# A change to a kernel

A Trainium2 kernel in raw Bass. Each change is traced through the code before it is run; then its result is given, and at the end why.

## The inputs

From the reference program:

~~~python
kernel_name = 'mk_adj_preln_d1_adj_r2_890202'
_drawn_inputs = setup_inputs
def setup_inputs(seed: int=0):
    np.random.seed(seed)
    _w = jnp.asarray
    def _rec_inputs():
        import jax
        import jax.numpy as jnp
        _gk = jax.random.key(seed)
        x = -0.0005207 + 1.001 * jax.random.normal(jax.random.fold_in(_gk, 1), (8192, 128), jnp.float32)
        _a = jax.random.bernoulli(jax.random.fold_in(_gk, 2), 0.000976562, (8192, 8192))
        _a = jnp.logical_or(_a, jnp.swapaxes(_a, -1, -2))
        _a = jnp.logical_or(_a, jnp.eye(8192, dtype=bool))
        _af = _a.astype(jnp.float32)
        _af = _af * jax.random.uniform(jax.random.fold_in(_gk, 3), (8192, 8192), jnp.float32, 0.05, 1)
        adj = _af
        return (x, adj)
    x, adj = _rec_inputs()
    def _L0_gnn_setup():
        import jax, jax.numpy as jnp
        import numpy as np
        N = 8192
        IN_DIM = 128
        OUT_DIM = 128
        def _message(X, A, W):
            deg = jnp.sum(A, axis=1, keepdims=True)
            A_norm = A / jnp.where(deg > 0, deg, 1.0)
            return A_norm @ X @ W
        key = jax.random.key(seed)
        k1, k2, k3, k4 = jax.random.split(key, 4)
        X = jax.random.normal(k1, (N, IN_DIM), dtype=jnp.float32)
        A = jax.random.uniform(k2, (N, N), dtype=jnp.float32)
        W_in = jax.random.normal(k3, (IN_DIM, OUT_DIM), dtype=jnp.float32) / np.sqrt(IN_DIM)
        W_out = jax.random.normal(k4, (IN_DIM, OUT_DIM), dtype=jnp.float32) / np.sqrt(IN_DIM)
        return {'X': X, 'A': A, 'W_in': W_in, 'W_out': W_out}
    _L0_gnn_all = _L0_gnn_setup()
    _L0_gnn_in = {k: v for k, v in _L0_gnn_all.items() if k in ('W_in', 'W_out')}
    del _L0_gnn_all
    return {'x': x, 'adj': adj, 'L0_gnn_W_in': _L0_gnn_in['W_in'], 'L0_gnn_W_out': _L0_gnn_in['W_out']}
def setup_inputs(seed=0):
    import zlib
    import numpy as np
    out = dict(_drawn_inputs(seed))
    spreads = {}
    factors = {}
    for name, (base, spread) in spreads.items():
        noise = np.random.default_rng([zlib.crc32(name.encode()), seed]).standard_normal(out[name].shape)
        drawn = base * np.exp(spread * noise) if base else spread * noise
        out[name] = jnp.asarray(drawn.astype(out[name].dtype))
    for name, factor in factors.items():
        out[name] = (out[name] * factor).astype(out[name].dtype)
    return out
~~~

## The kernel

This version passes the check below. Lines that stand in the diff are not repeated here, as marked.

~~~python
from contextlib import ExitStack
# ... lines 2 to 7 stand in the diff
    F32R = mybir.dt.float32r
    ALU = mybir.AluOpType
    ACT = mybir.ActivationFunctionType
    AX = mybir.AxisListType
    N, D = x.shape
    Q = 4
# ... lines 14 to 28 stand in the diff
            return ctx.enter_context(nc.sbuf_tensor(name, shape, dt))
        def pb(name):
# ... lines 31 to 37 stand in the diff
        w_in_sb = sb("w_in_sb", [P, D])
        w_out_sb = sb("w_out_sb", [P, D])
# ... lines 40 to 52 stand in the diff
        var_eps = sb("var_eps", [P, TILES])
        std = sb("std", [P, TILES])
        rstd = sb("rstd", [P, TILES])
        tmp = sb("tmp", [P, Q])
        tmp2 = sb("tmp2", [P, Q])
# ... lines 58 to 70 stand in the diff
        chunk_var = sem("chunk_var")
        chunk_std = sem("chunk_std")
        chunk_norm = sem("chunk_norm")
        chunk_hi = sem("chunk_hi")
# ... lines 75 to 82 stand in the diff
        col_used = sem("col_used")
        acc2_added = sem("acc2_added")
        out1_copied = sem("out1_copied")
        proj_ready = sem("proj_ready")
# ... lines 87 to 122 stand in the diff
            pool.wait_ge(ident_zeroed, 1)
# ... lines 124 to 268 stand in the diff
                dve.wait_ge(h_step, H_STEPS * c + 2 * Q)
                nc.vector.tensor_scalar(var_eps[:, tiles], mean_var[:, tiles, 1], LN_EPS, None,
                                        ALU.add).then_inc(chunk_var, 1)
            def chunk_normalise(c):
                tiles = slice(Q * c, Q * c + Q)
                dve.wait_ge(chunk_std, c + 1)
                steps = N_STEPS * c
                nc.vector.reciprocal(rstd[:, tiles], std[:, tiles]).then_inc(norm_step, 1)
                dve.wait_ge(norm_step, steps + 1)
                nc.vector.tensor_tensor(tmp[:, :], rstd[:, tiles], rstd[:, tiles], ALU.mult).then_inc(norm_step, 1)
                dve.wait_ge(norm_step, steps + 2)
                nc.vector.tensor_tensor(tmp2[:, :], tmp[:, :], var_eps[:, tiles], ALU.mult).then_inc(norm_step, 1)
                dve.wait_ge(norm_step, steps + 3)
                nc.vector.tensor_scalar(tmp[:, :], tmp2[:, :], -0.5, 1.5, ALU.mult, ALU.add).then_inc(norm_step, 1)
                dve.wait_ge(norm_step, steps + 4)
# ... lines 284 to 290 stand in the diff
                tiles = slice(Q * c, Q * c + Q)
                dve.wait_ge(chunk_hi, c + 1)
# ... lines 293 to 300 stand in the diff
                                        ALU.add).then_inc(acc2_added, 1)
            def guard(deg, step, count):
                nc.vector.tensor_scalar(tmp[:, :], deg, 0.0, None, ALU.max).then_inc(step, 1)
                dve.wait_ge(step, count + 1)
                nc.vector.scalar_tensor_tensor(tmp2[:, :], deg, 0.0, tmp[:, :], ALU.is_le, ALU.add).then_inc(step, 1)
                dve.wait_ge(step, count + 2)
                nc.vector.reciprocal(rdeg[:, :], tmp2[:, :]).then_inc(step, 1)
                dve.wait_ge(step, count + 3)
# ... lines 309 to 366 stand in the diff
            add_out2(LAST, BLOCKS - 1)
            finish_chunk(BLOCKS - 2, LAST + BLOCKS - 2)
            finish_rows(LAST, LAST + BLOCKS - 1)
            finish_chunk(BLOCKS - 1, LAST + BLOCKS)
def kernel(**inputs):
    import numpy as _np
    import concourse.bacc as _bacc
    from concourse import mybir as _mybir
    from concourse.bass_utils import run_bass_kernel_spmd as _run
    nc = _bacc.Bacc("TRN2", target_bir_lowering=False, num_devices=1)
    arrays, args = {}, []
    for name in ("x", "adj", "L0_gnn_W_in", "L0_gnn_W_out"):
        a = _np.ascontiguousarray(inputs[name])
        arrays[f"in_{name}"] = a
        args.append(nc.dram_tensor(f"in_{name}", a.shape, _mybir.dt.from_np(a.dtype), kind="ExternalInput").ap())
    shape = inputs["x"].shape
    args.append(nc.dram_tensor("out_0", shape, _mybir.dt.float32, kind="ExternalOutput").ap())
    gnn_layer_kernel(nc, *args)
    r = _run(nc, [arrays], core_ids=[0])
    return r.results[0]["out_0"]
~~~

## The check

Each version is built for the chip and then run in the instruction-level simulator with its race detector on. The run must end, and the outputs must be finite and agree with the reference within bounds. A version can fail by a data race, a semaphore race, a deadlock, NaN or inf, wrong values, a read of memory that it has not written, or a refusal by the build. The simulator fills memory that was never written with NaN and refuses most reads of bytes that still belong to an earlier tile.

## Change 1, to the kernel above

~~~diff
--- before.py
+++ after.py
@@ -2,6 +2,7 @@
 import concourse.bass as bass
 from concourse import mybir
 P = 128
+S = 32
 LN_EPS = 1e-5
 def gnn_layer_kernel(nc: bass.Bass, x: bass.AP, adj: bass.AP, w_in: bass.AP, w_out: bass.AP, out: bass.AP):
     F32 = mybir.dt.float32
@@ -14,15 +15,23 @@
     BW = Q * P
     PANELS = N // BW
     BLOCKS = N // BW
+    PAIRS = BLOCKS // 2
     TILES = N // P
-    UP = Q * BLOCKS
-    RAW = 4
+    UNITS = Q * BLOCKS
+    HALF = UNITS // 2
+    PAIR = 2 * Q
+    BUFS = 2
     RING = 4
     AHEAD = 2
-    assert D == P and PANELS == BLOCKS and BLOCKS % RAW == 0 and UP % RING == 0
-    x_tiles = x.rearrange("(t p) d -> p t d", p=P)
-    out_tiles = out.rearrange("(t p) d -> p t d", p=P)
-    adj_panels = adj.rearrange("(n q p) c -> n p q c", q=Q, p=P)
+    LAST = PANELS - 1
+    H_STEPS = 2 * Q
+    N_STEPS = 5
+    assert D == P and PANELS == BLOCKS and PAIRS % BUFS == 0 and UNITS % RING == 0
+    x_chunks = x.rearrange("(k p c) d -> k p (c d)", p=P, c=Q)
+    out_chunks = out.rearrange("(k p c) d -> k p (c d)", p=P, c=Q)
+    adj_panels = adj.rearrange("(n p c) j -> n p c j", p=P, c=Q)
+    adj_squares = adj.rearrange("(n i r) j -> n r i j", i=BW // S, r=S)
+    y_dram = nc.dram_tensor("y_rows", [PANELS, P, Q * D], F32, kind="Internal").ap()
     ctx = ExitStack()
     with ctx:
         def sb(name, shape, dt=F32):
@@ -31,7 +40,6 @@
             return ctx.enter_context(nc.psum_tensor(name, [P, BW], F32))
         def sem(name):
             return ctx.enter_context(nc.semaphore(name))
-        xy = sb("xy", [P, TILES, D])
         h_hi = sb("h_hi", [P, TILES, D], F32R)
         h_lo = sb("h_lo", [P, TILES, D], F32R)
         acc2 = sb("acc2", [P, N])
@@ -40,13 +48,18 @@
         ident = sb("ident", [P, P])
         colsum = sb("colsum", [P, TILES, PANELS])
         rowsum = sb("rowsum", [P, Q, BLOCKS])
-        raw = sb("raw", [P, RAW, Q, BW])
+        even = sb("even", [P, BUFS, Q, BW])
+        odd = sb("odd", [P, BUFS, Q, BW])
+        squares = sb("squares", [P, BUFS, BW // S, P])
+        col_t = sb("col_t", [P, 2, BW])
         row_hi = sb("row_hi", [P, RING, BW], F32R)
         row_lo = sb("row_lo", [P, RING, BW], F32R)
         col_hi = sb("col_hi", [P, RING, BW], F32R)
         col_lo = sb("col_lo", [P, RING, BW], F32R)
         hp_hi = sb("hp_hi", [P, Q, D], F32R)
         hp_lo = sb("hp_lo", [P, Q, D], F32R)
+        chunk = sb("chunk", [P, 2, Q, D])
+        rows = sb("rows", [P, Q, D])
         out1_sb = sb("out1_sb", [P, BW])
         stats = sb("stats", [P, Q, 6])
         mean_var = sb("mean_var", [P, TILES, 2])
@@ -58,13 +71,20 @@
         row_deg = sb("row_deg", [P, Q])
         col_deg = sb("col_deg", [P, Q])
         rdeg = sb("rdeg", [P, Q])
-        tr = [pb(f"tr{i}") for i in range(RING)]
+        norm = out1_sb[:, :].rearrange("p (q d) -> p q d", q=Q)
+        tr = [pb("tr0"), pb("tr1")]
         out2 = [pb("out2a"), pb("out2b")]
         out1 = pb("out1")
         proj = pb("proj")
-        x_loaded = [sem(f"x_loaded{c}") for c in range(BLOCKS)]
+        x_loaded = [sem("x_loaded0"), sem("x_loaded1")]
         w_loaded = sem("w_loaded")
-        raw_loaded = [sem(f"raw_loaded{r}") for r in range(RAW)]
+        even_loaded = [sem("even_loaded0"), sem("even_loaded1")]
+        odd_loaded = [sem("odd_loaded0"), sem("odd_loaded1")]
+        squares_loaded = [sem("squares_loaded0"), sem("squares_loaded1")]
+        rows_loaded = sem("rows_loaded")
+        y_stored = sem("y_stored")
+        y_loaded = [sem("y_loaded0"), sem("y_loaded1")]
+        out_stored = [sem("out_stored0"), sem("out_stored1")]
         ident_zeroed = sem("ident_zeroed")
         ident_ready = sem("ident_ready")
         acc2_zeroed = sem("acc2_zeroed")
@@ -75,8 +95,10 @@
         chunk_h = sem("chunk_h")
         hp_copied = sem("hp_copied")
         transposed = sem("transposed")
+        col_t_done = sem("col_t_done")
         row_hi_done = sem("row_hi_done")
-        row_lo_done = sem("row_lo_done")
+        row_lo_dve = sem("row_lo_dve")
+        row_lo_pool = sem("row_lo_pool")
         col_hi_done = sem("col_hi_done")
         col_lo_done = sem("col_lo_done")
         row_used = sem("row_used")
@@ -87,36 +109,47 @@
         proj_used = sem("proj_used")
         rowsum_read = sem("rowsum_read")
         h_step, norm_step, row_step, col_step = sem("h_step"), sem("norm_step"), sem("row_step"), sem("col_step")
-        out_stored = sem("out_stored")
-        norm = out1_sb[:, :].rearrange("p (q d) -> p q d", q=Q)
         block = ctx.enter_context(nc.Block())
         def wait(eng, semaphore, value):
             if not isinstance(value, int) or value > 0:
                 eng.wait_ge(semaphore, value)
-        LAST = PANELS - 1
-        H_STEPS = 2 * Q
-        N_STEPS = 5
+        def first_panel(p):
+            return isinstance(p, int) and p == 0
+        def on_pool(p, k):
+            return first_panel(p) or k % 2 == 1
+        def row_lo_count(p, k):
+            if first_panel(p):
+                return k + 1
+            return HALF * (p + 1 if on_pool(p, k) else p - 1) + k // 2 + 1
+        def loads_of_slot(p, m):
+            return PAIRS // BUFS * p + m // BUFS + 1
+        def row_tile(k):
+            source = even if k % PAIR < Q else odd
+            return source[:, k // PAIR % BUFS, k % Q, :]
+        def col_tile(k):
+            return 2 * (k // PAIR) + k % 2, k % PAIR // 2
+        def tile_columns(cols, c):
+            return cols.rearrange("p (i c) -> p c i", c=Q)[:, c]
         @block.sync
         def _(sp):
-            def load_x(c):
-                sp.dma_start(xy[:, Q * c:Q * c + Q, :], x_tiles[:, Q * c:Q * c + Q, :]).then_inc(x_loaded[c], 16)
-            def load_blocks(p):
-                for b in range(BLOCKS):
-                    wait(sp, transposed, UP * p + Q * (b - RAW + 1))
-                    wait(sp, row_lo_done, UP * p + Q * (b - RAW + 1))
-                    if isinstance(p, int) and p == 0 and b + 2 < BLOCKS:
-                        load_x(b + 2)
-                    src = adj_panels[p] if isinstance(p, int) else adj_panels[bass.ds(p, 1)].rearrange("a p q c -> (a p) q c")
-                    sp.dma_start(raw[:, b % RAW], src[:, :, BW * b:BW * b + BW]).then_inc(raw_loaded[b % RAW], 16)
-            load_x(0)
-            load_x(1)
-            load_blocks(0)
+            def load_pairs(p):
+                for m in range(PAIRS):
+                    slot = m % BUFS
+                    before = UNITS * p + PAIR * (m - BUFS)
+                    col = 2 * m * BW
+                    wait(sp, col_used, before + Q + 1)
+                    sp.dma_start(even[:, slot], adj_panels[p][:, :, col:col + BW]).then_inc(even_loaded[slot], 16)
+                    wait(sp, col_used, before + PAIR - 1)
+                    for a in range(Q):
+                        quad = col + BW + P * a
+                        sp.dma_start(squares[S * a:S * a + S, slot], adj_squares[p][:, :, quad:quad + P]
+                                     ).then_inc(squares_loaded[slot], 16)
+                    wait(sp, col_used, before + PAIR)
+                    sp.dma_start(odd[:, slot], adj_panels[p][:, :, col + BW:col + 2 * BW]
+                                 ).then_inc(odd_loaded[slot], 16)
+            load_pairs(0)
             with sp.Fori(1, PANELS) as p:
-                load_blocks(p)
-            for c in range(BLOCKS):
-                sp.wait_ge(proj_used, LAST + c + 1 if c < BLOCKS - 1 else PANELS + BLOCKS)
-                sp.dma_start(out_tiles[:, Q * c:Q * c + Q, :], xy[:, Q * c:Q * c + Q, :]).then_inc(out_stored, 16)
-            sp.wait_ge(out_stored, 16 * BLOCKS)
+                load_pairs(p)
         @block.gpsimd
         def _(pool):
             nc.gpsimd.memset(ident[:, :], 0.0).then_inc(ident_zeroed, 1)
@@ -124,145 +157,202 @@
             nc.gpsimd.affine_select(out=ident[:, :], in_=ident[:, :], compare_op=ALU.not_equal, fill=1.0, base=0,
                                     pattern=[[-1, P]], channel_multiplier=1).then_inc(ident_ready, 1)
             nc.gpsimd.memset(acc2[:, :], 0.0).then_inc(acc2_zeroed, 1)
-            def copy_panel_h(p):
-                for q in range(Q):
-                    wait(pool, row_used, UP * (p - 1) + UP - Q + q + 1)
-                    pool.wait_ge(chunk_h, p + 1)
-                    nc.gpsimd.tensor_copy(hp_hi[:, q:q + 1, :], h_hi[:, bass.ds(Q * p + q, 1), :]).then_inc(hp_copied, 1)
-                    nc.gpsimd.tensor_copy(hp_lo[:, q:q + 1, :], h_lo[:, bass.ds(Q * p + q, 1), :]).then_inc(hp_copied, 1)
-            copy_panel_h(0)
+            def split_units(p):
+                for k in range(UNITS):
+                    if on_pool(p, k):
+                        pool.wait_ge(row_hi_done, UNITS * p + k + 1)
+                        nc.gpsimd.tensor_tensor(row_lo[:, k % RING, :], row_tile(k),
+                                                row_hi[:, k % RING, :].bitcast(F32), ALU.subtract
+                                                ).then_inc(row_lo_pool, 1)
+            split_units(0)
             with pool.Fori(1, PANELS) as p:
-                copy_panel_h(p)
+                split_units(p)
         @block.tensor
         def _(pe):
-            def transpose(q, b, t):
-                return nc.tensor.transpose(tr[q % RING][:, P * t:P * t + P], raw[:, b % RAW, t, P * q:P * q + P],
+            def transpose(k, t):
+                source = even[:, k // PAIR % BUFS, t, :]
+                return nc.tensor.transpose(tr[k // 2 % 2][:, P * t:P * t + P], tile_columns(source, col_tile(k)[1]),
                                            ident[:, :])
-            def wait_transpose(p, b, q):
-                wait(pe, col_lo_done, UP * p + Q * b + q - RING + 1)
-                if q == 0:
-                    pe.wait_ge(raw_loaded[b % RAW], 16 * (BLOCKS // RAW * p + b // RAW + 1))
-            def project(rhs, lhs):
-                for q in range(Q):
-                    last = nc.tensor.matmul(proj[:, P * q:P * q + P], lhs[:, P * q:P * q + P], rhs[:, :],
-                                            start=True, stop=True)
-                last.then_inc(proj_ready, 1)
+            def wait_transpose(p, k):
+                wait(pe, col_lo_done, UNITS * p + k - 3)
+                if k % PAIR == 0:
+                    pe.wait_ge(even_loaded[k // PAIR % BUFS], 16 * loads_of_slot(p, k // PAIR))
             def project_panel(p, used):
                 pe.wait_ge(out1_copied, p + 1)
                 wait(pe, proj_used, used)
-                project(w_in_sb, out1_sb)
+                for q in range(Q):
+                    last = nc.tensor.matmul(proj[:, P * q:P * q + P], out1_sb[:, P * q:P * q + P], w_in_sb[:, :],
+                                            start=True, stop=True)
+                last.then_inc(proj_ready, 1)
             def project_chunk(c, used):
                 pe.wait_ge(acc2_added, BLOCKS * LAST + c + 1)
                 pe.wait_ge(proj_used, used)
-                project(w_out_sb, acc2[:, BW * c:BW * c + BW])
-            def multiply_blocks(p, first=False, last=False):
-                for b in range(BLOCKS):
-                    if not first and b == 1:
+                for q in range(Q):
+                    last = nc.tensor.matmul(proj[:, P * q:P * q + P], tile_columns(acc2[:, BW * c:BW * c + BW], q),
+                                            w_out_sb[:, :], start=True, stop=True)
+                last.then_inc(proj_ready, 1)
+            def multiply_units(p, last=False):
+                first = first_panel(p)
+                for k in range(UNITS):
+                    unit = UNITS * p + k
+                    b, q, slot = k // Q, k % Q, k % RING
+                    if k == Q and not first:
                         project_panel(p - 1, p - 1)
-                    if last and b >= 2:
-                        project_chunk(b - 2, PANELS - 1 + b - 2)
-                    for q in range(Q):
-                        unit = UP * p + Q * b + q
-                        ahead = Q * b + q + AHEAD
-                        transposes = not last or ahead < UP
-                        if transposes:
-                            ap, ab, aq = (p, ahead // Q, ahead % Q) if ahead < UP else (p + 1, 0, ahead - UP)
-                            wait_transpose(ap, ab, aq)
-                            transpose(aq, ab, 0)
-                        pe.wait_ge(row_lo_done, unit + 1)
-                        if b == 0:
-                            pe.wait_ge(hp_copied, 2 * (Q * p + q + 1))
-                        if q == 0:
-                            wait(pe, acc2_added, BLOCKS * p + b - 1)
-                        slot = q % RING
-                        o2 = out2[b % 2][:, :]
-                        nc.tensor.matmul(o2, hp_hi[:, q, :], row_hi[:, slot, :], start=q == 0, stop=False)
-                        if transposes:
-                            transpose(aq, ab, 1)
-                        nc.tensor.matmul(o2, hp_hi[:, q, :], row_lo[:, slot, :], start=False, stop=False)
-                        if transposes:
-                            transpose(aq, ab, 2)
-                        nc.tensor.matmul(o2, hp_lo[:, q, :], row_hi[:, slot, :], start=False,
-                                         stop=q == Q - 1).then_inc(row_used, 1)
-                        if transposes:
-                            transpose(aq, ab, 3).then_inc(transposed, 1)
-                        pe.wait_ge(col_lo_done, unit + 1)
-                        if b == 0 and q == 0:
-                            wait(pe, out1_copied, p)
-                        if first and q == 0:
-                            pe.wait_ge(chunk_h, b + 1)
-                        t = Q * b + q
-                        o1 = out1[:, :]
-                        nc.tensor.matmul(o1, h_hi[:, t, :], col_hi[:, slot, :], start=t == 0, stop=False)
-                        nc.tensor.matmul(o1, h_hi[:, t, :], col_lo[:, slot, :], start=False, stop=False)
-                        nc.tensor.matmul(o1, h_lo[:, t, :], col_hi[:, slot, :], start=False,
-                                         stop=t == TILES - 1).then_inc(col_used, 1)
+                    if q == 0 and last and b >= 2:
+                        project_chunk(b - 2, LAST + b - 2)
+                    ahead = k + AHEAD
+                    transposes = k % 2 == 0 and not (last and ahead >= UNITS)
+                    if transposes:
+                        wait_transpose(*((p, ahead) if ahead < UNITS else (p + 1, ahead - UNITS)))
+                        transpose(ahead % UNITS, 0)
+                    if on_pool(p, k):
+                        pe.wait_ge(row_lo_pool, row_lo_count(p, k))
+                    else:
+                        pe.wait_ge(row_lo_dve, row_lo_count(p, k))
+                    if b == 0:
+                        pe.wait_ge(hp_copied, 2 * (Q * p + q + 1))
+                    if q == 0:
+                        wait(pe, acc2_added, BLOCKS * p + b - 1)
+                    o2 = out2[b % 2][:, :]
+                    nc.tensor.matmul(o2, hp_hi[:, q, :], row_hi[:, slot, :], start=q == 0, stop=False)
+                    if transposes:
+                        transpose(ahead % UNITS, 1)
+                    nc.tensor.matmul(o2, hp_hi[:, q, :], row_lo[:, slot, :], start=False, stop=False)
+                    if transposes:
+                        transpose(ahead % UNITS, 2)
+                    nc.tensor.matmul(o2, hp_lo[:, q, :], row_hi[:, slot, :], start=False,
+                                     stop=q == Q - 1).then_inc(row_used, 1)
+                    if transposes:
+                        transpose(ahead % UNITS, 3).then_inc(transposed, 1)
+                    pe.wait_ge(col_lo_done, unit + 1)
+                    if k == 0:
+                        wait(pe, out1_copied, p)
+                    c, tile = col_tile(k)
+                    t = Q * c + tile
+                    if first:
+                        pe.wait_ge(chunk_h, c + 1)
+                    o1 = out1[:, :]
+                    nc.tensor.matmul(o1, h_hi[:, t, :], col_hi[:, slot, :], start=k == 0, stop=False)
+                    nc.tensor.matmul(o1, h_hi[:, t, :], col_lo[:, slot, :], start=False, stop=False)
+                    nc.tensor.matmul(o1, h_lo[:, t, :], col_hi[:, slot, :], start=False,
+                                     stop=k == UNITS - 1).then_inc(col_used, 1)
             pe.wait_ge(ident_ready, 1)
             pe.wait_ge(w_loaded, 32)
-            for q in range(AHEAD):
-                wait_transpose(0, 0, q)
-                for t in range(Q - 1):
-                    transpose(q, 0, t)
-                transpose(q, 0, Q - 1).then_inc(transposed, 1)
-            multiply_blocks(0, first=True)
+            wait_transpose(0, 0)
+            for t in range(Q - 1):
+                transpose(0, t)
+            transpose(0, Q - 1).then_inc(transposed, 1)
+            multiply_units(0)
             with pe.Fori(1, LAST) as p:
-                multiply_blocks(p)
-            multiply_blocks(LAST, last=True)
-            project_chunk(BLOCKS - 2, PANELS - 1 + BLOCKS - 2)
-            project_panel(LAST, PANELS - 1 + BLOCKS - 1)
-            project_chunk(BLOCKS - 1, PANELS + BLOCKS - 1)
+                multiply_units(p)
+            multiply_units(LAST, last=True)
+            project_chunk(BLOCKS - 2, LAST + BLOCKS - 2)
+            project_panel(LAST, LAST + BLOCKS - 1)
+            project_chunk(BLOCKS - 1, LAST + BLOCKS)
         @block.scalar
         def _(act):
-            act.dma_start(w_in_sb[:, :], w_in).then_inc(w_loaded, 16)
-            act.dma_start(w_out_sb[:, :], w_out).then_inc(w_loaded, 16)
+            def flat(tiles):
+                return tiles.rearrange("p q d -> p (q d)")
+            def load_x(c):
+                wait(act, chunk_norm, c - 1)
+                act.dma_start(flat(chunk[:, c % 2]), x_chunks[c]).then_inc(x_loaded[c % 2], 16)
+            def load_rows(p):
+                wait(act, y_stored, 16 * p)
+                act.dma_start(flat(rows[:, :, :]), x_chunks[p]).then_inc(rows_loaded, 16)
+            def store_y(p):
+                act.wait_ge(proj_used, p + 1)
+                act.dma_start(y_dram[p], flat(rows[:, :, :])).then_inc(y_stored, 16)
+            def load_y(c):
+                wait(act, out_stored[c % 2], 16 * (c // 2))
+                act.dma_start(flat(chunk[:, c % 2]), y_dram[c]).then_inc(y_loaded[c % 2], 16)
+            def store_out(c):
+                act.wait_ge(proj_used, LAST + c + 1 if c < BLOCKS - 1 else PANELS + BLOCKS)
+                done = chunk[:, c % 2] if c < BLOCKS - 1 else rows[:, :, :]
+                act.dma_start(out_chunks[c], flat(done)).then_inc(out_stored[c % 2], 16)
             def chunk_sqrt(c):
+                tiles = slice(Q * c, Q * c + Q)
                 act.wait_ge(chunk_var, c + 1)
-                tiles = slice(Q * c, Q * c + Q)
                 nc.scalar.activation(std[:, tiles], var_eps[:, tiles], ACT.Sqrt).then_inc(chunk_std, 1)
             def chunk_relu(c):
                 act.wait_ge(chunk_norm, c + 1)
                 nc.scalar.activation(h_hi[:, Q * c:Q * c + Q, :], norm, ACT.Relu).then_inc(chunk_hi, 1)
-            def split_units(p, first=False):
-                for b in range(BLOCKS):
-                    for q in range(Q):
-                        unit = UP * p + Q * b + q
-                        slot = q % RING
-                        if q == 0:
-                            act.wait_ge(raw_loaded[b % RAW], 16 * (BLOCKS // RAW * p + b // RAW + 1))
-                        if b == 0 and q == 0:
-                            wait(act, rowsum_read, p)
-                        wait(act, row_used, unit - RING + 1)
-                        nc.scalar.activation(row_hi[:, slot, :], raw[:, b % RAW, q, :], ACT.Copy,
-                                             accum_out=rowsum[:, q, b:b + 1]).then_inc(row_hi_done, 1)
-                        act.wait_ge(transposed, unit + 1)
-                        wait(act, col_used, unit - RING + 1)
-                        t = Q * b + q
-                        nc.scalar.activation(col_hi[:, slot, :], tr[slot][:, :], ACT.Copy,
-                                             accum_out=colsum[:, t, bass.ds(p, 1)]).then_inc(col_hi_done, 1)
-                        if first and q == 1 and b + 2 < BLOCKS:
-                            chunk_sqrt(b + 2)
-                        if first and q == 2 and b + 1 < BLOCKS:
-                            chunk_relu(b + 1)
-                        if not first and b == 0 and q == 1:
-                            copy_out1(p - 1)
             def copy_out1(p):
-                act.wait_ge(col_used, UP * p + UP)
+                act.wait_ge(col_used, UNITS * p + UNITS)
                 wait(act, proj_ready, p)
                 nc.scalar.activation(out1_sb[:, :], out1[:, :], ACT.Copy).then_inc(out1_copied, 1)
-            chunk_sqrt(0)
-            chunk_relu(0)
-            chunk_sqrt(1)
-            split_units(0, first=True)
-            with act.Fori(1, PANELS) as p:
+            def split_units(p, last=False):
+                first = first_panel(p)
+                for k in range(UNITS):
+                    unit = UNITS * p + k
+                    b, q, slot, m = k // Q, k % Q, k % RING, k // PAIR
+                    if q == 0:
+                        loaded = (even_loaded, odd_loaded)[b % 2][m % BUFS]
+                        act.wait_ge(loaded, 16 * loads_of_slot(p, m))
+                    if k == 0:
+                        wait(act, rowsum_read, p)
+                    wait(act, row_used, unit - RING + 1)
+                    nc.scalar.activation(row_hi[:, slot, :], row_tile(k), ACT.Copy,
+                                         accum_out=rowsum[:, q, b:b + 1]).then_inc(row_hi_done, 1)
+                    if k % 2 == 0:
+                        act.wait_ge(transposed, HALF * p + k // 2 + 1)
+                        source = tr[k // 2 % 2][:, :]
+                    else:
+                        act.wait_ge(col_t_done, HALF * p + k // 2 + 1)
+                        source = col_t[:, k // 2 % 2, :]
+                    wait(act, col_used, unit - RING + 1)
+                    c, tile = col_tile(k)
+                    nc.scalar.activation(col_hi[:, slot, :], source, ACT.Copy,
+                                         accum_out=colsum[:, Q * c + tile, bass.ds(p, 1)]).then_inc(col_hi_done, 1)
+                    if first:
+                        if q == 0 and b + 2 < BLOCKS:
+                            if b + 4 < BLOCKS:
+                                load_x(b + 4)
+                        if q == 2 and b + 2 < BLOCKS:
+                            chunk_relu(b + 2)
+                        if q == 3 and b + 3 < BLOCKS:
+                            chunk_sqrt(b + 3)
+                    else:
+                        if k == 1:
+                            copy_out1(p - 1)
+                        if b == 3 and q == 0:
+                            store_y(p - 1)
+                        if b == 5 and q == 0:
+                            load_rows(p)
+                    if last:
+                        if b == 0 and q == 2:
+                            load_y(0)
+                            load_y(1)
+                        if b >= 3 and q == 1:
+                            store_out(b - 3)
+                        if b >= 3 and q == 3:
+                            load_y(b - 1)
+            load_x(0)
+            load_x(1)
+            act.dma_start(w_in_sb[:, :], w_in).then_inc(w_loaded, 16)
+            act.dma_start(w_out_sb[:, :], w_out).then_inc(w_loaded, 16)
+            load_rows(0)
+            for c in range(2):
+                chunk_sqrt(c)
+                chunk_relu(c)
+                load_x(c + 2)
+            chunk_sqrt(2)
+            split_units(0)
+            with act.Fori(1, LAST) as p:
                 split_units(p)
+            split_units(LAST, last=True)
             copy_out1(LAST)
+            for c in range(BLOCKS - 3, BLOCKS):
+                store_out(c)
+            act.wait_ge(out_stored[0], 16 * BLOCKS // 2)
+            act.wait_ge(out_stored[1], 16 * BLOCKS // 2)
+            act.wait_ge(y_stored, 16 * LAST)
         @block.vector
         def _(dve):
             def chunk_stats(c):
                 tiles = slice(Q * c, Q * c + Q)
-                dve.wait_ge(x_loaded[c], 16)
-                for q in range(Q):
-                    nc.vector.bn_stats(stats[:, q, :], xy[:, Q * c + q, :]).then_inc(h_step, 1)
+                dve.wait_ge(x_loaded[c % 2], 16 * (c // 2 + 1))
+                for q in range(Q):
+                    nc.vector.bn_stats(stats[:, q, :], chunk[:, c % 2, q, :]).then_inc(h_step, 1)
                 dve.wait_ge(h_step, H_STEPS * c + Q)
                 for q in range(Q):
                     nc.vector.bn_aggr(mean_var[:, Q * c + q, :], stats[:, q, :]).then_inc(h_step, 1)
@@ -284,7 +374,7 @@
                 nc.vector.tensor_tensor(tmp2[:, :], rstd[:, tiles], tmp[:, :], ALU.mult).then_inc(norm_step, 1)
                 dve.wait_ge(norm_step, steps + 5)
                 for q in range(Q):
-                    last = nc.vector.tensor_scalar(norm[:, q, :], xy[:, Q * c + q, :], mean_var[:, Q * c + q, 0:1],
+                    last = nc.vector.tensor_scalar(norm[:, q, :], chunk[:, c % 2, q, :], mean_var[:, Q * c + q, 0:1],
                                                    tmp2[:, q:q + 1], ALU.subtract, ALU.mult)
                 last.then_inc(chunk_norm, 1)
             def chunk_low(c):
@@ -293,8 +383,8 @@
                 nc.vector.scalar_tensor_tensor(h_lo[:, tiles, :], norm, 0.0, h_hi[:, tiles, :].bitcast(F32),
                                                ALU.max, ALU.subtract).then_inc(chunk_h, 1)
             def add_out2(p, b):
-                dve.wait_ge(row_used, UP * p + Q * b + Q)
-                if b == 0 and isinstance(p, int) and p == 0:
+                dve.wait_ge(row_used, UNITS * p + Q * b + Q)
+                if b == 0 and first_panel(p):
                     dve.wait_ge(acc2_zeroed, 1)
                 cols = slice(BW * b, BW * b + BW)
                 nc.vector.tensor_tensor(acc2[:, cols], out2[b % 2][:, :], acc2[:, cols],
@@ -309,58 +399,82 @@
             def sum_rows():
                 nc.vector.tensor_reduce(row_deg[:, :], rowsum[:, :, :], AX.X, ALU.add).then_inc(rowsum_read, 1)
             def finish_rows(p, uses):
+                dve.wait_ge(rows_loaded, 16 * (p + 1))
                 dve.wait_ge(rowsum_read, p + 1)
                 guard(row_deg[:, :], row_step, 3 * p)
                 dve.wait_ge(proj_ready, uses + 1)
                 for q in range(Q):
-                    tile = xy[:, bass.ds(Q * p + q, 1), :]
-                    part = proj[:, P * q:P * q + P].rearrange("p (a d) -> p a d", a=1)
-                    last = nc.vector.scalar_tensor_tensor(tile, part, rdeg[:, q:q + 1], tile, ALU.mult, ALU.add)
+                    last = nc.vector.scalar_tensor_tensor(rows[:, q, :], proj[:, P * q:P * q + P], rdeg[:, q:q + 1],
+                                                          rows[:, q, :], ALU.mult, ALU.add)
                 last.then_inc(proj_used, 1)
             def finish_chunk(c, uses):
-                dve.wait_ge(col_hi_done, UP * LAST + Q * c + Q)
+                dve.wait_ge(col_hi_done, UNITS * LAST + PAIR * (c // 2 + 1))
                 nc.vector.tensor_reduce(col_deg[:, :], colsum[:, Q * c:Q * c + Q, :], AX.X, ALU.add).then_inc(col_step, 1)
                 dve.wait_ge(col_step, 4 * c + 1)
                 guard(col_deg[:, :], col_step, 4 * c + 1)
                 dve.wait_ge(proj_ready, uses + 1)
-                dve.wait_ge(proj_used, uses)
-                for q in range(Q):
-                    tile = xy[:, Q * c + q, :]
+                if c < BLOCKS - 1:
+                    dve.wait_ge(y_loaded[c % 2], 16 * (c // 2 + 1))
+                else:
+                    dve.wait_ge(proj_used, uses)
+                for q in range(Q):
+                    tile = chunk[:, c % 2, q, :] if c < BLOCKS - 1 else rows[:, q, :]
                     last = nc.vector.scalar_tensor_tensor(tile, proj[:, P * q:P * q + P], rdeg[:, q:q + 1], tile,
                                                           ALU.mult, ALU.add)
                 last.then_inc(proj_used, 1)
-            def split_units(p, first=False, last=False):
-                for b in range(BLOCKS):
-                    for q in range(Q):
-                        unit = UP * p + Q * b + q
-                        slot = q % RING
+            def copy_h(p, q):
+                wait(dve, row_used, UNITS * p - Q + q + 1)
+                dve.wait_ge(chunk_h, p + 1)
+                nc.vector.tensor_copy(hp_hi[:, q:q + 1, :], h_hi[:, bass.ds(Q * p + q, 1), :]).then_inc(hp_copied, 1)
+                nc.vector.tensor_copy(hp_lo[:, q:q + 1, :], h_lo[:, bass.ds(Q * p + q, 1), :]).then_inc(hp_copied, 1)
+            def transpose_odd(p, k):
+                slot = k // PAIR % BUFS
+                if k % PAIR == 1:
+                    dve.wait_ge(squares_loaded[slot], 16 * Q * loads_of_slot(p, k // PAIR))
+                tile = squares[:, slot].rearrange("p i (s c) -> p c i s", c=Q)[:, col_tile(k)[1]]
+                nc.vector.transpose(col_t[:, k // 2 % 2, :].rearrange("p (t m) -> p m t", t=Q),
+                                    tile).then_inc(col_t_done, 1)
+            def split_units(p, last=False):
+                first = first_panel(p)
+                for k in range(UNITS):
+                    unit = UNITS * p + k
+                    b, q, slot = k // Q, k % Q, k % RING
+                    if k % 2 == 0:
+                        wait(dve, col_hi_done, unit - 2)
+                        wait(dve, col_lo_done, unit - 2)
+                        transpose_odd(p, k + 1)
+                    if b == 0:
+                        copy_h(p, q)
+                    if not on_pool(p, k):
                         dve.wait_ge(row_hi_done, unit + 1)
-                        nc.vector.tensor_tensor(row_lo[:, slot, :], raw[:, b % RAW, q, :],
-                                                row_hi[:, slot, :].bitcast(F32), ALU.subtract).then_inc(row_lo_done, 1)
-                        dve.wait_ge(col_hi_done, unit + 1)
-                        nc.vector.tensor_tensor(col_lo[:, slot, :], tr[slot][:, :],
-                                                col_hi[:, slot, :].bitcast(F32), ALU.subtract).then_inc(col_lo_done, 1)
-                        if q == 1 and b > 0:
-                            add_out2(p, b - 1)
-                        if q == 1 and b == 0 and not first:
-                            add_out2(p - 1, BLOCKS - 1)
-                        if first:
-                            if q == 0 and b + 2 < BLOCKS:
-                                chunk_stats(b + 2)
-                            if q == 1 and b + 1 < BLOCKS:
-                                chunk_normalise(b + 1)
-                            if q == 3 and b + 1 < BLOCKS:
-                                chunk_low(b + 1)
-                        elif b == 1 and q == 3:
-                            finish_rows(p - 1, p - 1)
-                        if last and b >= 2 and q == 3:
-                            finish_chunk(b - 2, LAST + b - 2)
+                        nc.vector.tensor_tensor(row_lo[:, slot, :], row_tile(k), row_hi[:, slot, :].bitcast(F32),
+                                                ALU.subtract).then_inc(row_lo_dve, 1)
+                    dve.wait_ge(col_hi_done, unit + 1)
+                    source = tr[k // 2 % 2][:, :] if k % 2 == 0 else col_t[:, k // 2 % 2, :]
+                    nc.vector.tensor_tensor(col_lo[:, slot, :], source, col_hi[:, slot, :].bitcast(F32),
+                                            ALU.subtract).then_inc(col_lo_done, 1)
+                    if q == 1 and b > 0:
+                        add_out2(p, b - 1)
+                    if k == 1 and not first:
+                        add_out2(p - 1, BLOCKS - 1)
+                    if first:
+                        if q == 1 and b + 2 < BLOCKS:
+                            chunk_normalise(b + 2)
+                        if q == 2 and b + 3 < BLOCKS:
+                            chunk_stats(b + 3)
+                        if q == 3 and b + 2 < BLOCKS:
+                            chunk_low(b + 2)
+                    elif b == 1 and q == 3:
+                        finish_rows(p - 1, p - 1)
+                    if last and b >= 2 and q == 3:
+                        finish_chunk(b - 2, LAST + b - 2)
                 sum_rows()
-            chunk_stats(0)
-            chunk_normalise(0)
-            chunk_low(0)
-            chunk_stats(1)
-            split_units(0, first=True)
+            for c in range(2):
+                chunk_stats(c)
+                chunk_normalise(c)
+                chunk_low(c)
+            chunk_stats(2)
+            split_units(0)
             with dve.Fori(1, LAST) as p:
                 split_units(p)
             split_units(LAST, last=True)
~~~

### Trace

1. Hunks in order.
 - Constants: `S = 32`, `UNITS`=64, `HALF`=32, `PAIR`=8, `PAIRS`=8, `BUFS`=2. Row order changes to `(n p c)`; `adj_squares` and DRAM `y_rows` are new.
 - Buffers: `xy` and `raw` go. `even`, `odd`, `squares`, `col_t`, `chunk`, `rows` come. `norm` stays a view of `out1_sb`.
 - PSUM: `tr` shrinks from four banks to two.
 - Semaphores: load semaphores per slot, `y_*`, `rows_loaded`, `col_t_done`, and `row_lo_dve`/`row_lo_pool`.
 - SP: loads in pairs. Pool: row_lo subtraction. PE: transposes even units only.
 - ACT: takes the x, rows, y and output DMAs, and a new place for x loads and LayerNorm steps.
 - DVE: odd transposes, `copy_h`, the rest of row_lo, a new LayerNorm schedule.

2. Space. In bytes per partition: h_hi, h_lo and acc2 98304; weights and ident 1536; colsum and rowsum 4352; even, odd and squares 49152; col_t 4096; four rings 32768; hp 4096; chunk, rows and out1_sb 8192; small tiles about 1.5 KiB. PSUM uses six banks of eight. Both fit.

3. Layout of the odd transposes. `squares[32a+r, slot, i, jj]` holds row 32i+r, column 128a+jj of the odd block. The view picks column 4s+tile, so a 32x32 block transpose puts column 4(32a+s)+tile on partition 32a+s. Flat output element 32i+r = 4m+t lands at 128t+m through `"p (t m) -> p m t"`. The PE path for even units writes row 4p+t at `P*t+p` too. The two layouts agree, and `col_tile(k)` pairs them with h tile `Q*c+tile`. Whether the builder takes input and output views of different free shapes here is not stated by the Trainium skill.

4. Slot reuse on SP. For m=2, p=0: even waits `col_used` 5, squares 7, odd 8. The last reader of `even` is the transpose of unit 6, issued at k=4 before the unit-4 col matmuls that give `col_used` 5; TensorE matmuls complete in program order, as the Trainium skill's page on TensorE states. The last squares transpose (unit 7) is issued on DVE at k=6 ahead of col_lo 6, which `col_used` 7 needs. Odd row reads end before `col_used` 8. These hold.

5. Counts of row_lo. Panel 0 gives 64 Pool increments. For p=1, k=1 the count is 32*2+0+1=65; for DVE at p=1, k=0 it is 1. `tr` reuse: unit 4 waits `col_lo_done` 1, unit 0's last reader. `col_t` reuse: at k=4, DVE waits `col_hi_done` 2 and `col_lo_done` 2, covering unit 1. Unit 1's pair of readers is thus done before unit 5 overwrites buffer 0.

6. ACT and DVE prologue. ACT issues `load_x(0)`, `load_x(1)`, then for c=0: `chunk_sqrt(0)`, `chunk_relu(0)`, `load_x(2)`, which waits `chunk_norm` 1. For c=1 it does the same, and `load_x(3)` waits `chunk_norm` 2. Then comes `chunk_sqrt(2)`. DVE runs stats, normalise and low for c=0 and 1, so `chunk_norm` is 2, then `chunk_stats(2)`, whose `x_loaded[0]` wait of 32 is met by `load_x(2)`. The prologue ends on both engines, with `chunk_std` going to 3.

7. First trip of panel 0 on ACT. At k=0 ACT writes row_hi 0, waits `transposed` 1 and writes col_hi 0, so `col_hi_done` is 1. Then `if q == 0 and b + 2 < BLOCKS:` and `if b + 4 < BLOCKS: load_x(b + 4)` give `load_x(4)`. Its first line is `wait(act, chunk_norm, c - 1)`, that is `chunk_norm` >= 3. The value is 2 after step 6. Who raises it to 3?

8. The only increment is `last.then_inc(chunk_norm, 1)` in `chunk_normalise`. The third call is `if q == 1 and b + 2 < BLOCKS: chunk_normalise(b + 2)` on DVE, at k=1. DVE at k=0 waits for squares, transposes unit 1, runs `copy_h(0, 0)`, waits `col_hi_done` 1 (met), and writes col_lo 0. At k=1, `copy_h(0, 1)` needs `chunk_h` 1, which is met; panel 0 has no DVE row_lo. Next stands `dve.wait_ge(col_hi_done, unit + 1)`, that is 2, ahead of the normalise call.

9. Does anything give `col_hi_done` 2? Only ACT's col_hi activation of unit 1 does, and it comes after `load_x(4)` in ACT's stream. ACT waits for `chunk_norm` 3, DVE for `col_hi_done` 2; each increment lies behind the other's wait. Could the load's wait be only the DMA queue's, leaving ACT free? The Trainium skill's DMA page says DMA engines do not wait on semaphores; the wait is on the issuing sequencer, here ACT's, ahead of its later instructions. No early x load can slip past either: slot 0 is still owned by chunk 2, so the value 3 is the one that is truly required. The cycle closes on every schedule.

10. The others follow. PE does unit 0 and then waits `col_lo_done` 2 at unit 1. Pool stops at its `row_hi_done` wait for unit 1. SP waits on `col_used` 5. None of them increments `chunk_norm` or `col_hi_done`.

11. Remaining places, briefly. In the last panel, `store_out(c)` on ACT at unit 4c+13 waits for `finish_chunk(c)` at DVE unit 4c+11, which needs `col_hi_done` of pair c//2, `load_y(c)` issued at 4c+7 or earlier, and `proj_ready` from `project_chunk(c)` on PE at unit 4c+8; no cycle there. `load_y(14)` comes after the `y_stored` 240 wait in `load_rows(15)`. The final counts of 128, 128 and 240 match. Register indexing such as `adj_panels[p]` and `y_dram[p - 1]` replaces a `bass.ds` form; no printed line settles whether the builder takes it, and this leaves a small chance of refusal.

12. Weighing. The wait cycle between `load_x(4)` on ACT and `chunk_normalise(2)` on DVE is certain and is met in the second unit of the first panel, before any output. The possible refusals of the build in steps 3 and 11 rest on unseen behaviour. The forecast is a deadlock.

Verdict before the run: it deadlocks (chance of passing: 3 in 100).

### Result

The version deadlocked.

~~~text
DeadlockException: Deadlock detected!
simulate(): machine quiescent with 29 timeline(s) still parked — deadlock:
  core 0 I-3327: parked on SemWait { wait: SyncWait { sync_type: semaphore, id: 120, ant_name: Some("chunk_norm"), wait_mode: sem_ge_imm, wait_value: Some(3), wait_reg: None }, receive_overhead_ns: 4 }
  core 0 I-416: parked on SemWait { wait: SyncWait { sync_type: semaphore, id: 126, ant_name: Some("row_hi_done"), wait_mode: sem_ge_imm, wait_value: Some(2), wait_reg: None }, receive_overhead_ns: 35 }
  core 0 I-5180: parked on SemWait { wait: SyncWait { sync_type: semaphore, id: 129, ant_name: Some("col_hi_done"), wait_mode: sem_ge_imm, wait_value: Some(2), wait_reg: None }, receive_overhead_ns: 7 }
[cut]
~~~

## Trying a fix

Steps 7 to 9 found it: I-3327, parked on `chunk_norm` 3, is the wait of `load_x(4)`; I-5180, parked on `col_hi_done` 2, likely stands before `chunk_normalise(2)`. The load must follow unit 4b+1's `col_hi`; `q == 2` already needs that norm for `chunk_relu`.

~~~diff
--- before.py
+++ after.py
@@ -305,5 +305,5 @@
                                          accum_out=colsum[:, Q * c + tile, bass.ds(p, 1)]).then_inc(col_hi_done, 1)
                     if first:
-                        if q == 0 and b + 2 < BLOCKS:
+                        if q == 2 and b + 2 < BLOCKS:
                             if b + 4 < BLOCKS:
                                 load_x(b + 4)
~~~

ACT now issues `col_hi` for units 4b+1 and 4b+2 before `load_x(b + 4)` waits for `chunk_norm` b+3, so DVE can reach `chunk_normalise(b + 2)`. `chunk_stats(b + 4)` runs one block later, after the load is issued. No count or byte changes. The build evidently accepted the register indexing and transpose views, since the simulator ran; a later race or a wrong value from the odd transpose remains possible, but the recounted layouts and waits agree. Chance of passing: 86 in 100.

The patched version passed the check.

The run confirms that the wait cycle is gone and that no further fault shows in the simulator; the patched version was not run on a chip. The patch cures the fault: the load still waits for its slot to be free, and `chunk_relu(b + 2)` beside it needs the same count. It gives up only the issue point at `q == 0`, which could not work. I-5180 does stand before `chunk_normalise(2)`: only DVE waits on `col_hi_done`, and the first of its waits for 2 is the one in unit 1, ahead of that call.

## Why change 1 failed

Two in-order streams must not each wait for an increment that stands behind the other's wait; such a wait in one direction alone closes no cycle. The rule comes from the code and from the Trainium skill's DMA page, by which a DMA's semaphore wait is the issuing sequencer's. Before the change SP issued the x loads, each chunk into its own part of `xy`, so no load waited for `chunk_norm` or held ACT back. A chip would hang too.

The trace in hindsight. The forecast before the run, a deadlock, was right, and steps 7 to 9 decided it.

Step 10 is false in "PE does unit 0 and then waits `col_lo_done` 2 at unit 1". At unit 1 PE first meets `pe.wait_ge(row_lo_pool, row_lo_count(p, k))`, and in panel 0 `row_lo_count` is 2. Pool has given only 1, since it is held before unit 1's subtraction. PE therefore stops there; the conclusion that PE raises neither semaphore of the cycle stands.

Steps 3 and 11 left open, on unseen builder behaviour, whether the transpose views and indexing such as `adj_panels[p]` are accepted. The simulator started, so the build took them, and the patched version keeps them and passes.

To carry over. When a wait is placed in an engine's stream, as here with a load that needs a free buffer, count the awaited semaphore at that exact unit. Then check that the missing increment does not need, directly or through other engines, anything that stands later in the waiting engine's stream.
